# A change to a kernel

A Trainium2 kernel in raw Bass. Each change is traced through the code before it is run; then its result is given, and at the end why.

## The inputs

From the reference program:

~~~python
kernel_name = 'mk_gnn_resnorm_d1_gnn_r8_14d9f1'
_drawn_inputs = setup_inputs
def setup_inputs(seed: int=0):
    np.random.seed(seed)
    _w = jnp.asarray
    def _rec_inputs():
        import jax
        import jax.numpy as jnp
        _gk = jax.random.key(seed)
        x = -0.0006008 + 1.001 * jax.random.normal(jax.random.fold_in(_gk, 1), (6250, 256), jnp.float32)
        src = jax.random.randint(jax.random.fold_in(_gk, 2), (100000,), 0, 6250, jnp.int32)
        dst = jax.random.randint(jax.random.fold_in(_gk, 3), (100000,), 0, 6250, jnp.int32)
        _o = jnp.argsort(dst, stable=True)
        src = src[_o]
        dst = dst[_o]
        return (x, src, dst)
    x, src, dst = _rec_inputs()
    def _L0_gnn_setup():
        import jax, jax.numpy as jnp
        import numpy as np
        N_NODES = 1250
        N_EDGES = 40000
        D = 256
        key = jax.random.key(seed)
        k1, k2, k3, k4, k5 = jax.random.split(key, 5)
        x = jax.random.normal(k1, (N_NODES, D), dtype=jnp.float32)
        src = jax.random.randint(k2, (N_EDGES,), 0, N_NODES, dtype=jnp.int32)
        dst = jax.random.randint(k3, (N_EDGES,), 0, N_NODES, dtype=jnp.int32)
        s = 1.0 / np.sqrt(D)
        theta_w = jax.random.uniform(k4, (D, D), jnp.float32, -s, s)
        theta_b = jnp.zeros((D,), jnp.float32)
        phi_w = jax.random.uniform(k5, (D, D), jnp.float32, -s, s)
        phi_b = jnp.zeros((D,), jnp.float32)
        return {'x': x, 'src': src, 'dst': dst, 'theta_w': theta_w, 'theta_b': theta_b, 'phi_w': phi_w, 'phi_b': phi_b}
    _L0_gnn_all = _L0_gnn_setup()
    _L0_gnn_in = {k: v for k, v in _L0_gnn_all.items() if k in ('theta_w', 'theta_b', 'phi_w', 'phi_b')}
    del _L0_gnn_all
    return {'x': x, 'src': src, 'dst': dst, 'L0_gnn_theta_w': _L0_gnn_in['theta_w'], 'L0_gnn_theta_b': _L0_gnn_in['theta_b'], 'L0_gnn_phi_w': _L0_gnn_in['phi_w'], 'L0_gnn_phi_b': _L0_gnn_in['phi_b']}
def setup_inputs(seed=0):
    import zlib
    import numpy as np
    out = dict(_drawn_inputs(seed))
    spreads = {'L0_gnn_theta_b': (0.0, 0.1), 'L0_gnn_phi_b': (0.0, 0.1)}
    factors = {}
    for name, (base, spread) in spreads.items():
        noise = np.random.default_rng([zlib.crc32(name.encode()), seed]).standard_normal(out[name].shape)
        drawn = base * np.exp(spread * noise) if base else spread * noise
        out[name] = jnp.asarray(drawn.astype(out[name].dtype))
    for name, factor in factors.items():
        out[name] = (out[name] * factor).astype(out[name].dtype)
    return out
~~~

## The kernel

This version passes the check below. Parts that the changes do not touch are left out, as marked.

~~~python
from contextlib import ExitStack
import concourse.bass as bass
from concourse import mybir
P = 128
ALU = mybir.AluOpType
ACT = mybir.ActivationFunctionType
F32 = mybir.dt.float32
BF16 = mybir.dt.bfloat16
I32 = mybir.dt.int32
AX_X = mybir.AxisListType.X
FLT_MAX = 3.4028234663852886e38
EPS = 1e-5
CHUNK = 7
GROUPS = (5, 4, 4, 4)
QUARTER = 4
def build(nc, x, xt, src, dst, theta_t, phi_t, theta_b, phi_b, out):
    N, D = x.shape
    E = src.shape[0]
    NT = (N + P - 1) // P
    KC = D // P
    STEPS = (E + P - 1) // P
    U = sum(GROUPS)
    NG = len(GROUPS)
    START = [sum(GROUPS[:g]) for g in range(NG)]
    TURNS = STEPS // U
    FULL_P = E // STEPS
    REST = E - FULL_P * STEPS
    MIX = 3
    EARLY = MIX * U
    CONVERT = 3
    BESIDE = EARLY // CONVERT
    COUNT = (TURNS - BESIDE - MIX) // 2
    LAST = TURNS - BESIDE - 3 * MIX - COUNT
    MIX_AT, COUNT_AT, LAST_AT = BESIDE, BESIDE + 3 * MIX, BESIDE + 3 * MIX + COUNT
    GATHERED = TURNS - MIX
    A_BESIDE, A_MIX = 2, 3
    A_LOOP = A_BESIDE * BESIDE + A_MIX * MIX
    CHUNKS = NT // CHUNK
    assert STEPS % U == 0 and NT % CHUNK == 0 and CHUNKS % 2 == 1 and D % P == 0 and FULL_P == P - 1
    assert BESIDE + MIX + 2 * COUNT == TURNS and LAST > 0 and NT - CHUNK <= A_LOOP <= NT
    ACC0 = (0, 4, 0, 4)
    OUT_TURNS = (NT - 1) // (4 * QUARTER)
    assert OUT_TURNS * 4 * QUARTER == NT - 1
    LAST_ROWS = N - (NT - 1) * P
    FAR = 1 << 20
    with ExitStack() as ctx:
        def sb(name, shape, dt=F32):
            return ctx.enter_context(nc.sbuf_tensor(name, shape, dt))
        def ps(name, shape):
            return ctx.enter_context(nc.psum_tensor(name, shape, F32))
        def sem(name):
            return ctx.enter_context(nc.semaphore(name))
        b_table = nc.dram_tensor("b_table", (NT * P, D), F32).ap()
        runmax = nc.dram_tensor("runmax", (P * STEPS, D), F32).ap()
# ... lines 55 to 61 left out
        x_sb = early[:, 0:NT, :]
        a_sb = sb("a_sb", [P, NT, D])
        rows = sb("rows", [P, U, D])
        hist = sb("hist", [P, U, D])
        idx = sb("idx", [P, STEPS + 2 * U], I32)
# ... lines 67 to 79 left out
        part = sb("part", [P, 1])
        ident = sb("ident", [P, P])
        ones = sb("ones", [P, P])
        below = sb("below", [P, NT])
        zero_b = sb("zero_b", [P, P], BF16)
        small = sb("small", [P, 16])
# ... lines 86 to 90 left out
        counts = sb("counts", [P, P])
        csum = sb("csum", [P, P])
        ends = sb("ends", [P, P])
        end_row = sb("end_row", [P, NT], I32)
        has = sb("has", [P, NT])
# ... lines 96 to 102 left out
        dwin = hist_flat[:, 0:STEPS + 2].bitcast(I32)
# ... lines 104 to 110 left out
        ps_a = ps("ps_a", [P, 2, D])
        ps_h = ps("ps_h", [P, 2, D])
        b_psum = [acc[:, 0, :], acc[:, 2, :], acc[:, 4, :], acc[:, 6, :], ps_t[:, 0, :], ps_b[:, 0, :],
                  ps_a[:, 0, :]]
        assert len(b_psum) == CHUNK
        s_w = sem("weights_loaded")
        s_xt = [sem(f"xt_chunk_loaded{h}") for h in range(2)]
        s_at = [sem(f"xt_tile_loaded{j}") for j in range(A_MIX)]
        s_idx = sem("src_loaded")
        s_dst = sem("dst_loaded")
        s_bias = sem("bias_loaded")
        s_x = sem("x_loaded")
        s_iota = sem("iotas_made")
        s_diff = sem("diff_made")
        s_bmm = sem("b_tile_in_psum")
        s_bev = sem("b_tile_evacuated")
        s_bout = [sem(f"b_chunk_written{h}") for h in range(2)]
        s_prep = sem("prep_steps")
        s_pad = sem("pads_cleared")
# ... lines 130 to 146 left out
        s_hotused = sem("one_hots_used")
        s_csum = sem("counts_summed")
        s_before = sem("edges_before_tiles")
        s_ends = sem("last_edges_by_tile")
        s_turned = sem("last_edges_and_counts_turned")
# ... lines 152 to 165 left out
        def a_tile(j):
            return CHUNK + j
        block = ctx.enter_context(nc.Block())
        @block.sync
        def _(sp):
            by_chunk = xt.rearrange("(c j) p k n -> c p j (k n)", j=CHUNK)
            xt_flat = xt_sb[:].rearrange("p j k n -> p j (k n)")
            table = b_table.rearrange("(c j p) d -> c p j d", j=CHUNK, p=P)
            def load(c, h):
                sp.dma_start(xt_flat[:, h * CHUNK:(h + 1) * CHUNK], by_chunk[c]).then_inc(s_xt[h], 16)
            def load_at(c, h):
                sp.dma_start(xt_flat[:, h * CHUNK:(h + 1) * CHUNK],
                             by_chunk[bass.ds(c, 1)].rearrange("a p j n -> p (a j) n")).then_inc(s_xt[h], 16)
            def store_at(c, h):
                sp.dma_start(table[bass.ds(c, 1)].rearrange("a p j d -> p (a j) d"),
                             rows[:, h * CHUNK:(h + 1) * CHUNK, :]).then_inc(s_bout[h], 16)
            sp.dma_start(theta_sb[:], theta_t.rearrange("(c p) d -> p c d", p=P)).then_inc(s_w, 16)
            load(0, 0)
            sp.dma_start(diff_sb[:], phi_t.rearrange("(c p) d -> p c d", p=P)).then_inc(s_w, 16)
            load(1, 1)
            sp.wait_ge(s_bmm, CHUNK)
            load(2, 0)
            sp.wait_ge(s_bev, CHUNK)
            sp.dma_start(table[0], rows[:, 0:CHUNK, :]).then_inc(s_bout[0], 16)
            with sp.Fori(1, (CHUNKS - 1) // 2) as m:
                sp.wait_ge(s_bmm, m * 2 * CHUNK)
                load_at(m * 2 + 1, 1)
                sp.wait_ge(s_bev, m * 2 * CHUNK)
                store_at(m * 2 - 1, 1)
                sp.wait_ge(s_bmm, m * 2 * CHUNK + CHUNK)
                load_at(m * 2 + 2, 0)
                sp.wait_ge(s_bev, m * 2 * CHUNK + CHUNK)
                store_at(m * 2, 0)
            sp.wait_ge(s_bev, (CHUNKS - 1) * CHUNK)
            sp.dma_start(table[CHUNKS - 2], rows[:, CHUNK:2 * CHUNK, :]).then_inc(s_bout[1], 16)
            sp.wait_ge(s_bmm, (CHUNKS - 1) * CHUNK)
            for j in range(A_MIX):
                t = j if j < A_BESIDE else A_BESIDE * BESIDE + j
                sp.dma_start(xt_flat[:, a_tile(j)], xt[t].rearrange("p k n -> p (k n)")).then_inc(s_at[j], 16)
            sp.wait_ge(s_bev, NT)
            sp.dma_start(table[CHUNKS - 1], rows[:, 0:CHUNK, :]).then_inc(s_bout[0], 16)
            def maxima_out(turn):
                for g, n in enumerate(GROUPS):
                    sp.wait_ge(s_copied[g], turn + 1)
                    sp.dma_start(runmax_by_p[:, bass.ds(turn * U + START[g], n), :],
                                 hist[:, START[g]:START[g] + n, :]).then_inc(s_hout[g], 16)
            def next_tiles(done, first, n):
                sp.wait_ge(s_amm, done)
                for j in range(n):
                    sp.dma_start(xt_flat[:, a_tile(j):a_tile(j) + 1],
                                 xt[bass.ds(first + j, 1)].rearrange("a p k n -> p a (k n)")
                                 ).then_inc(s_at[j], 16)
            A_PRE = NT - A_LOOP
            with sp.Fori(0, BESIDE) as i:
                maxima_out(i)
                next_tiles(i * A_BESIDE + (A_PRE + A_BESIDE), i * A_BESIDE + A_BESIDE, A_BESIDE)
            with sp.Fori(0, MIX) as i:
                maxima_out(i * 3 + MIX_AT)
                maxima_out(i * 3 + (MIX_AT + 1))
                maxima_out(i * 3 + (MIX_AT + 2))
                next_tiles(i * A_MIX + (A_PRE + A_BESIDE * BESIDE + A_MIX),
                           i * A_MIX + (A_BESIDE * BESIDE + A_MIX), A_MIX)
            sp.wait_ge(s_fold, COUNT_AT * U)
            full = x[0:(NT - 1) * P].rearrange("(t p) d -> p t d", p=P)
            sp.dma_start(x_sb[:, 0:NT - 1, :], full).then_inc(s_x, 16)
            sp.wait_ge(s_pad, 2)
            sp.dma_start(x_sb[0:LAST_ROWS, NT - 1, :], x[(NT - 1) * P:N]).then_inc(s_x, 16)
            with sp.Fori(COUNT_AT, TURNS) as turn:
                maxima_out(turn)
            out_tiles = out[0:(NT - 1) * P].rearrange("(t p) d -> p t d", p=P)
            with sp.Fori(0, OUT_TURNS) as c:
# ... lines 237 to 246 left out
        def _(pool):
            nc.gpsimd.iota(cols_i[:], pattern=[[1, P]], base=0, channel_multiplier=0).then_inc(s_iota, 1)
            nc.gpsimd.iota(part_i[:], pattern=[[1, 1]], base=0, channel_multiplier=1).then_inc(s_iota, 1)
            nc.gpsimd.iota(pos_i, pattern=[[1, STEPS]], base=0, channel_multiplier=0).then_inc(s_iota, 1)
            pool.wait_ge(s_idx, 32)
            for m in range(MIX):
                for s in range(U):
                    k = (MIX_AT + 3 * m + 1) * U + s
                    pool.indirect_dma_start(
                        out=early[:, m * U + s, :], out_offset=None, in_=x,
                        in_offset=bass.IndirectOffsetOnAxis(ap=idx[:, k:k + 1], axis=0)
                    ).then_inc(s_xrows, 16)
            pool.wait_ge(s_bout[0], 16 * (CHUNKS + 1) // 2)
            pool.wait_ge(s_bout[1], 16 * (CHUNKS // 2))
            with pool.Fori(0, GATHERED) as i:
                for g, n in enumerate(GROUPS):
                    pool.wait_ge(s_stage[g], i + 1)
                    pool.nop(nofuse=True)
                    for s in range(START[g], START[g] + n):
                        pool.indirect_dma_start(
                            out=rows[:, s, :], out_offset=None, in_=b_table,
                            in_offset=bass.IndirectOffsetOnAxis(ap=stage[:, s:s + 1], axis=0)
                        ).then_inc(s_got[g], 16)
            for g in range(NG):
                pool.wait_ge(s_hout[g], 16 * TURNS)
            pool.wait_ge(s_masked, 1)
            pool.indirect_dma_start(
                out=fix[:], out_offset=None, in_=runmax,
                in_offset=bass.IndirectOffsetOnAxis(ap=fix_row[:], axis=0),
                bounds_check=E - 1, oob_is_err=False).then_inc(s_fixin, 16)
            pool.wait_ge(s_fixed, 1)
            pool.indirect_dma_start(
                out=runmax, out_offset=bass.IndirectOffsetOnAxis(ap=fix_row[:], axis=0), in_=fix[:],
                in_offset=None, bounds_check=E - 1, oob_is_err=False).then_inc(s_fixout, 16)
            pool.wait_ge(s_fixout, 16)
            for t in range(NT):
                turn, q = divmod(t // QUARTER, 4)
                if turn and t % QUARTER == 0:
                    pool.wait_ge(s_end[q], 16 * QUARTER * turn)
                pool.indirect_dma_start(
                    out=a_sb[:, t, :], out_offset=None, in_=runmax,
                    in_offset=bass.IndirectOffsetOnAxis(ap=end_row[:, t:t + 1], axis=0),
                    compute_op=ALU.add).then_inc(s_end[q], 16)
        @block.scalar
        def _(act):
            act.wait_ge(s_pad, 1)
            act.dma_start(idx[0:FULL_P, 0:STEPS],
                          src[0:FULL_P * STEPS].rearrange("(p k) -> p k", k=STEPS)).then_inc(s_idx, 16)
            act.dma_start(idx[FULL_P:P, 0:REST],
                          src[FULL_P * STEPS:E].rearrange("(p k) -> p k", p=1)).then_inc(s_idx, 16)
            act.dma_start(dwin[0:FULL_P, 1:STEPS + 1],
                          dst[0:FULL_P * STEPS].rearrange("(p k) -> p k", k=STEPS)).then_inc(s_dst, 16)
            act.dma_start(dwin[FULL_P:P, 1:REST + 1],
                          dst[FULL_P * STEPS:E].rearrange("(p k) -> p k", p=1)).then_inc(s_dst, 16)
            ends_of_runs = dst[0:FULL_P * STEPS].rearrange("(p k) -> p k", k=STEPS)
            with nc.allow_non_contiguous_dma(reason="one number per partition"):
                act.dma_start(dwin[1:P, 0:1], ends_of_runs[:, STEPS - 1:STEPS]).then_inc(s_dst, 16)
                starts = dst[STEPS:FULL_P * STEPS].rearrange("(p k) -> p k", k=STEPS)
                act.dma_start(dwin[0:FULL_P - 1, STEPS + 1:STEPS + 2], starts[:, 0:1]).then_inc(s_dst, 16)
                act.dma_start(dwin[FULL_P - 1:FULL_P, STEPS + 1:STEPS + 2],
                              dst[FULL_P * STEPS:FULL_P * STEPS + 1].rearrange("(p k) -> p k", p=1)
                              ).then_inc(s_dst, 16)
            act.dma_start(bias[:], theta_b.rearrange("(a d) -> a d", a=1).broadcast_to([P, D])).then_inc(s_bias, 16)
            act.dma_start(bias2[:], phi_b.rearrange("(a d) -> a d", a=1).broadcast_to([P, D])).then_inc(s_bias, 16)
            def evacuate(base, h):
                for j in range(CHUNK):
                    act.wait_ge(s_bmm, base + j + 1)
                    nc.scalar.copy(rows[:, h * CHUNK + j, :], b_psum[j]).then_inc(s_bev, 1)
            evacuate(0, 0)
            evacuate(CHUNK, 1)
            act.wait_ge(s_bout[0], 16)
            evacuate(2 * CHUNK, 0)
            with act.Fori(2, (CHUNKS - 1) // 2 + 1) as m:
                for h in (1, 0):
                    act.wait_ge(s_bout[h], m * 16 - 16 * h)
                    evacuate(m * 2 * CHUNK - h * CHUNK, h)
            act.wait_ge(s_const, 1)
            def maxima_copy(turn, g, first):
                act.wait_ge(s_fold, turn * U + (START[g] + GROUPS[g]))
                if not first:
                    act.wait_ge(s_hout[g], turn * 16)
                nc.scalar.copy(hist[:, START[g]:START[g] + GROUPS[g] - 1, :],
                               acc[:, ACC0[g]:ACC0[g] + GROUPS[g] - 1, :]).then_inc(s_copied[g], 1)
            def transposed(i, r):
                act.wait_ge(s_ct, i * CONVERT + (r + 1))
                nc.scalar.copy(conv_t[:].rearrange("p k n -> p (k n)"), ps_t[:, 0, :]).then_inc(s_cte, 1)
            def converted(i, r):
                act.wait_ge(s_cb, i * CONVERT + (r + 1))
                act.nop(nofuse=True)
                nc.scalar.copy(early[:, bass.ds(i * CONVERT + r, 1), :].rearrange("p a d -> p (a d)"),
                               ps_b[:, 0, :]).then_inc(s_cbe, 1)
            def beside(i, first):
                if first:
                    act.wait_ge(s_xrows, 16 * EARLY)
                else:
                    act.wait_ge(s_ct, i * CONVERT)
                    act.nop(nofuse=True)
                nc.scalar.copy(conv_in[:], early[:, bass.ds(i * CONVERT, CONVERT), :]).then_inc(s_cin, 1)
                for g in range(NG):
                    maxima_copy(i, g, first)
                    if g > 0:
                        converted(i, g - 1)
                    if g < CONVERT:
                        transposed(i, g)
# ... lines 351 to 357 left out
            for g in range(NG):
                act.wait_ge(s_hout[g], 16 * TURNS)
            def deviation(quarters, first, tiles):
                act.wait_ge(s_var, quarters + 1)
                these = slice(first, first + tiles)
                nc.scalar.activation(sd[:, these], meanvar[:, these, 1], ACT.Sqrt,
                                     bias=eps[:, 0:1]).then_inc(s_sd, 1)
            def normalise(quarters, first, tiles, slot):
                act.wait_ge(s_scale, quarters + 1)
                for j in range(tiles):
                    nc.scalar.activation(hist[:, slot + j, :], hist[:, slot + j, :], ACT.Identity,
                                         scale=rstd[:, first + j:first + j + 1],
                                         bias=shift[:, first + j:first + j + 1]).then_inc(s_norm, 1)
# ... lines 371 to 375 left out
            normalise(4 * OUT_TURNS, 0, 1, U - 1)
        @block.tensor
        def _(pe):
            def table(base, h, first):
                for j in range(CHUNK):
                    if not first:
                        pe.wait_ge(s_bev, base - CHUNK + j + 1)
                    for k in range(KC):
                        mm = pe.matmul(b_psum[j], xt_sb[:, h * CHUNK + j, k, :], diff_sb[:, k, :],
                                       start=(k == 0), stop=(k == KC - 1))
                    mm.then_inc(s_bmm, 1)
            pe.wait_ge(s_diff, 1)
            pe.wait_ge(s_xt[0], 16)
            table(0, 0, True)
            with pe.Fori(1, (CHUNKS - 1) // 2 + 1) as m:
                for h in (1, 0):
                    pe.wait_ge(s_xt[h], m * 16 + 16 * (1 - h))
                    table(m * 2 * CHUNK - h * CHUNK, h, False)
            A_PRE = NT - A_LOOP
            def a_product(done, slot):
                pe.wait_ge(s_aev, done)
                for k in range(KC):
                    mm = pe.matmul(ps_a[:, 0, :], xt_sb[:, slot, k, :], theta_sb[:, k, :],
                                   start=(k == 0), stop=(k == KC - 1))
                mm.then_inc(s_amm, 1)
            pe.wait_ge(s_bev, NT)
            for t in range(A_LOOP, NT):
                k0 = t - A_LOOP
# ... lines 404 to 410 left out
            pe.wait_ge(s_const, 1)
            pe.matmul(ps_b[:, 0, 0:P], ones[:], diag[:], start=True, stop=True).then_inc(s_flags, 1)
            pe.matmul(ps_h[0:NT, 0, 0:P], zero_b[:, 0:NT], zero_b[:], start=True, stop=False,
                      skip_group_check=True)
            pe.wait_ge(s_const, 2)
            def count(share):
                pe.wait_ge(s_hot, share + 1)
                for s in range(U):
                    mm = pe.matmul(ps_h[0:NT, 0, 0:P], hot_hi[:, s, :], hot_lo[:, s, :],
                                   start=False, stop=False, skip_group_check=True)
                mm.then_inc(s_hotused, 1)
            def convert(i, r, first):
                if not first or r:
# ... lines 424 to 434 left out
            def beside(i, first):
                for j in range(A_BESIDE):
                    pe.wait_ge(s_at[j], i * 16 + 16)
                    a_product(i * A_BESIDE + (A_PRE + j), a_tile(j))
                    if j == 0:
                        pe.wait_ge(s_cin, i + 1)
                        for r in range(CONVERT):
                            convert(i, r, first)
                count(i)
# ... lines 444 to 446 left out
            with pe.Fori(0, MIX) as i:
                for j in range(A_MIX):
                    pe.wait_ge(s_at[j], i * 16 + (16 + 16 * BESIDE * (j < A_BESIDE)))
                    a_product(i * A_MIX + (A_PRE + A_BESIDE * BESIDE + j), a_tile(j))
                count(i + BESIDE)
            with pe.Fori(BESIDE + MIX, TURNS) as share:
                count(share)
            pe.matmul(ps_h[0:NT, 0, 0:P], zero_b[:, 0:NT], zero_b[:], start=False, stop=True,
                      skip_group_check=True).then_inc(s_hotused, 1)
            pe.wait_ge(s_aev, NT)
            pe.wait_ge(s_csum, 1)
            pe.matmul(ps_a[0:NT, 0, 0:1], below[0:NT, :], csum[0:NT, P - 1:P], start=True,
                      stop=True).then_inc(s_before, 1)
            pe.wait_ge(s_ends, 2)
            pe.transpose(ps_a[:, 0, 0:NT], ends[0:NT, :], ident[0:NT, 0:NT]).then_inc(s_turned, 1)
            pe.transpose(ps_h[:, 0, 0:NT], counts[0:NT, :], ident[0:NT, 0:NT]).then_inc(s_turned, 1)
            pe.wait_ge(s_cbe, EARLY)
            pe.wait_ge(s_fold, STEPS)
# ... lines 465 to 472 left out
        def _(dve):
            prep = [0]
            def then(ins):
                prep[0] += 1
                ins.then_inc(s_prep, 1)
                dve.wait_ge(s_prep, prep[0])
            nc.vector.memset(idx[:], 0)
            nc.vector.memset(dwin, -1).then_inc(s_pad, 1)
            dve.wait_ge(s_w, 32)
            nc.vector.tensor_tensor(diff_sb[:], diff_sb[:], theta_sb[:], ALU.subtract).then_inc(s_diff, 1)
            dve.wait_ge(s_idx, 32)
            for g, n in enumerate(GROUPS):
                nc.vector.tensor_copy(stage[:, START[g]:START[g] + n],
                                      idx[:, START[g]:START[g] + n]).then_inc(s_stage[g], 1)
            dve.wait_ge(s_iota, 3)
            nc.vector.tensor_copy(cols[:], cols_i[:])
# ... lines 489 to 521 left out
            dve.wait_ge(s_bias, 32)
            nc.vector.tensor_tensor(bias[:], bias[:], bias2[:], ALU.add).then_inc(s_const, 1)
            dve.wait_ge(s_const, 1)
            A_PRE = NT - A_LOOP
            def a_out(done, tile):
                dve.wait_ge(s_amm, done + 1)
                nc.vector.tensor_tensor(tile, ps_a[:, 0, :], bias[:], ALU.add).then_inc(s_aev, 1)
            for t in range(A_LOOP, NT):
                a_out(t - A_LOOP, a_sb[:, t, :])
            dve.wait_ge(s_flags, 1)
            then(nc.vector.tensor_scalar(carry_on[:], ps_b[:, 0, 0:P], -2.0, 1.0, ALU.mult, ALU.add))
            nc.vector.tensor_scalar(carry_on[:], carry_on[:], FLT_MAX, None, ALU.mult).then_inc(s_const, 1)
            def fold_turn(turn, gathered, ahead, first, early_at=None):
                if not first:
                    dve.wait_ge(s_fold, turn * U)
                nc.vector.tensor_copy(reset_now[:], reset[:, bass.ds(turn * U, U)]).then_inc(s_reset, 1)
                dve.wait_ge(s_reset, turn + 1)
                for g, n in enumerate(GROUPS):
                    if early_at is None:
                        dve.wait_ge(s_got[g], gathered * (16 * n) + 16 * n)
                    if g >= 2:
                        dve.wait_ge(s_copied[g - 2], turn + 1)
                    elif not first:
                        dve.wait_ge(s_copied[g + 2], turn)
                    for s in range(n):
                        k = START[g] + s
                        former = acc[:, ACC0[g] + s - 1, :] if s else hist[:, (k - 1) % U, :]
                        new = acc[:, ACC0[g] + s, :] if s < n - 1 else hist[:, k, :]
                        if early_at is None:
                            row = rows[:, k, :]
                        else:
                            row = early[:, bass.ds(early_at + k, 1), :].rearrange("p a d -> p (a d)")
                        if s == n - 1 and not first:
                            dve.wait_ge(s_hout[g], turn * 16)
                        if not first or k:
                            dve.wait_ge(s_fold, turn * U + k)
                        nc.vector.scalar_tensor_tensor(new, former, reset_now[:, k:k + 1], row,
                                                       ALU.min, ALU.max).then_inc(s_fold, 1)
                    if early_at is None:
                        dve.wait_ge(s_fold, turn * U + (START[g] + n))
                        nc.vector.tensor_copy(stage[:, START[g]:START[g] + n],
                                              idx[:, bass.ds((turn + ahead) * U + START[g], n)]
                                              ).then_inc(s_stage[g], 1)
            def one_hots(share, first):
                if not first:
                    dve.wait_ge(s_hotused, share)
                nc.vector.tensor_tensor(hot_hi[:], cols_b[:, 0:NT].unsqueeze(1).broadcast_to([P, U, NT]),
                                        hi[:, bass.ds(share * U, U)].unsqueeze(2).broadcast_to([P, U, NT]),
                                        ALU.is_equal)
                nc.vector.tensor_tensor(hot_lo[:], cols_b[:].unsqueeze(1).broadcast_to([P, U, P]),
                                        lo[:, bass.ds(share * U, U)].unsqueeze(2).broadcast_to([P, U, P]),
                                        ALU.is_equal).then_inc(s_hot, 1)
            def a_at(t):
                return a_sb[:, bass.ds(t, 1), :].rearrange("p a d -> p (a d)")
            def beside(i, first):
                fold_turn(i, i, 1, first)
                for j in range(A_BESIDE):
                    a_out(i * A_BESIDE + (A_PRE + j), a_at(i * A_BESIDE + j))
                    if j == 0:
                        one_hots(i, first)
            beside(0, True)
            with dve.Fori(1, BESIDE) as i:
                beside(i, False)
            with dve.Fori(0, MIX) as i:
                def a_mix(j):
                    a_out(i * A_MIX + (A_PRE + A_BESIDE * BESIDE + j), a_at(i * A_MIX + (A_BESIDE * BESIDE + j)))
                fold_turn(i * 3 + MIX_AT, i * 2 + BESIDE, 2, False)
                a_mix(0)
                dve.wait_ge(s_cbe, EARLY)
                fold_turn(i * 3 + (MIX_AT + 1), None, None, False, early_at=i * U)
                a_mix(1)
                one_hots(i + BESIDE, False)
                fold_turn(i * 3 + (MIX_AT + 2), i * 2 + (BESIDE + 1), 1, False)
                a_mix(2)
            nc.vector.memset(x_sb[96:P, NT - 1, :], 0.0).then_inc(s_pad, 1)
            with dve.Fori(0, COUNT) as i:
                fold_turn(i + COUNT_AT, i + (BESIDE + 2 * MIX), 1, False)
                for r in range(2):
                    one_hots(i * 2 + (BESIDE + MIX + r), False)
            dve.wait_ge(s_hotused, TURNS + 1)
            nc.vector.tensor_copy(counts[0:NT, :], ps_h[0:NT, 0, 0:P]).then_inc(s_ends, 1)
            nc.vector.tensor_tensor_scan(csum[0:NT, :], ones[0:NT, :], ps_h[0:NT, 0, 0:P], 0.0, ALU.mult,
                                         ALU.add).then_inc(s_csum, 1)
            dve.wait_ge(s_csum, 1)
            dve.wait_ge(s_before, 1)
            then(nc.vector.tensor_scalar(small[0:NT, 7:8], ps_a[0:NT, 0, 0:1], -1.0, None, ALU.add))
            nc.vector.tensor_scalar(ends[0:NT, :], csum[0:NT, :], small[0:NT, 7:8], 0.0, ALU.add,
                                    ALU.max).then_inc(s_ends, 1)
            dve.wait_ge(s_turned, 2)
            nc.vector.tensor_copy(end_row[:], ps_a[:, 0, 0:NT])
            then(nc.vector.tensor_scalar(has[:], ps_h[:, 0, 0:NT], 0.5, 2.0, ALU.is_gt, ALU.mult))
            then(nc.vector.tensor_scalar(has[:], has[:], 1.0, FLT_MAX, ALU.subtract, ALU.mult))
            def mask(t):
                nc.vector.tensor_scalar(a_at(t), a_at(t), has[:, bass.ds(t, 1)], None, ALU.min)
            MASKED = NT // LAST
            assert MASKED * LAST == NT
            with dve.Fori(0, LAST) as i:
                fold_turn(i + LAST_AT, i + (GATHERED - LAST), 1, False)
                for j in range(MASKED):
                    mask(i * MASKED + j)
            nc.vector.memset(small[:, 8:9], 0.0).then_inc(s_masked, 1)
            dve.wait_ge(s_lastt, 1)
            for k in range(KC):
                nc.vector.tensor_tensor_scan(scanned[:, k, 1:P + 1], carry_on[:], ps_t[:, 0, k * P:(k + 1) * P],
                                             -FLT_MAX, ALU.min, ALU.max).then_inc(s_scan, 1)
            dve.wait_ge(s_carry, 1)
            dve.wait_ge(s_fixin, 16)
            nc.vector.tensor_tensor(fix[:], fix[:], ps_b[:, 0, :], ALU.max).then_inc(s_fixed, 1)
            def drop_infinite(o, y, ready_sem, ready):
                dve.wait_ge(ready_sem, ready)
                nc.vector.scalar_tensor_tensor(y, y, FLT_MAX, y, ALU.is_le, ALU.mult).then_inc(s_o, 1)
            def statistics(o, y, xs, z, first, tiles, written_sem, written):
                if written_sem is not None:
                    dve.wait_ge(written_sem, written)
                dve.wait_ge(s_o, o)
                nc.vector.scalar_tensor_tensor(z, y, 0.0, xs, ALU.max, ALU.add).then_inc(s_o, 1)
                dve.wait_ge(s_o, o + 1)
                for j in range(tiles):
# ... lines 640 to 645 left out
            def scales(quarters, o, first, tiles):
                these = slice(first, first + tiles)
                dve.wait_ge(s_sd, quarters + 1)
                nc.vector.reciprocal(rstd[:, these], sd[:, these]).then_inc(s_o, 1)
                dve.wait_ge(s_o, o + 1)
                nc.vector.scalar_tensor_tensor(shift[:, these], meanvar[:, these, 0], -1.0, rstd[:, these],
                                               ALU.mult, ALU.mult).then_inc(s_scale, 1)
            PER_QUARTER = 2 + 2 * QUARTER
            dve.wait_ge(s_x, 32)
            for g in range(NG):
                dve.wait_ge(s_hout[g], 16 * TURNS)
            def out_turn(c, first):
                for q in range(4):
                    o = c * (4 * PER_QUARTER) + (q * PER_QUARTER - (q > 0))
                    tiles = bass.ds(c * 4 * QUARTER + q * QUARTER, QUARTER)
                    z = hist[:, q * QUARTER:(q + 1) * QUARTER, :]
                    drop_infinite(o, a_sb[:, tiles, :], s_end[q], (c + 1) * (16 * QUARTER))
                    if q:
                        scales(c * 4 + (q - 1), o + 1, (q - 1) * QUARTER, QUARTER)
                    statistics(o + (2 if q else 1), a_sb[:, tiles, :], x_sb[:, tiles, :], z, q * QUARTER, QUARTER,
                               None if first else s_out[q], c * 16)
                scales(c * 4 + 3, c * (4 * PER_QUARTER) + (4 * PER_QUARTER - 1), 3 * QUARTER, QUARTER)
# ... lines 668 to 674 left out
_INS = ["x", "xt", "src", "dst", "theta_t", "phi_t", "theta_b", "phi_b"]
def kernel(x, src, dst, L0_gnn_theta_w, L0_gnn_theta_b, L0_gnn_phi_w, L0_gnn_phi_b):
# ... lines 677 to 692 left out
    for name in _INS:
        a = np.ascontiguousarray(arrays[name])
        ins[f"in_{name}"] = a
        args.append(nc.dram_tensor(f"in_{name}", a.shape, mybir.dt.from_np(a.dtype), kind="ExternalInput").ap())
    out = nc.dram_tensor("out", (n, d), F32, kind="ExternalOutput").ap()
# ... lines 698 to 701 left out
~~~

## The check

Each version is built for the chip and then run in the instruction-level simulator with its race detector on. The run must end, and the outputs must be finite and agree with the reference within bounds. A version can fail by a data race, a semaphore race, a deadlock, NaN or inf, wrong values, a read of memory that it has not written, or a refusal by the build. The simulator fills memory that was never written with NaN and refuses most reads of bytes that still belong to an earlier tile.

## Change 1, to the kernel above

~~~diff
--- before.py
+++ after.py
@@ -11,6 +11,7 @@
 FLT_MAX = 3.4028234663852886e38
 EPS = 1e-5
 CHUNK = 7
+PARTS = (4, 3)
 GROUPS = (5, 4, 4, 4)
 QUARTER = 4
 def build(nc, x, xt, src, dst, theta_t, phi_t, theta_b, phi_b, out):
@@ -26,18 +27,24 @@
     FULL_P = E // STEPS
     REST = E - FULL_P * STEPS
     MIX = 3
+    MIX_TURNS = 5
     EARLY = MIX * U
     CONVERT = 3
     BESIDE = EARLY // CONVERT
-    COUNT = (TURNS - BESIDE - MIX) // 2
-    LAST = TURNS - BESIDE - 3 * MIX - COUNT
-    MIX_AT, COUNT_AT, LAST_AT = BESIDE, BESIDE + 3 * MIX, BESIDE + 3 * MIX + COUNT
+    MIX_SHARES = 3
+    COUNT = (TURNS - BESIDE - MIX_SHARES * MIX) // 2
+    LAST = TURNS - BESIDE - MIX_TURNS * MIX - COUNT
+    MIX_AT, COUNT_AT = BESIDE, BESIDE + MIX_TURNS * MIX
+    LAST_AT = COUNT_AT + COUNT
     GATHERED = TURNS - MIX
     A_BESIDE, A_MIX = 2, 3
     A_LOOP = A_BESIDE * BESIDE + A_MIX * MIX
     CHUNKS = NT // CHUNK
     assert STEPS % U == 0 and NT % CHUNK == 0 and CHUNKS % 2 == 1 and D % P == 0 and FULL_P == P - 1
-    assert BESIDE + MIX + 2 * COUNT == TURNS and LAST > 0 and NT - CHUNK <= A_LOOP <= NT
+    assert BESIDE + MIX_SHARES * MIX + 2 * COUNT == TURNS and LAST > 1 and sum(PARTS) == CHUNK and NT - CHUNK <= A_LOOP <= NT
+    X_TILES = 4
+    X_LOADS = (NT - 1) // X_TILES
+    assert X_LOADS * X_TILES == NT - 1 and X_LOADS < COUNT + LAST
     ACC0 = (0, 4, 0, 4)
     OUT_TURNS = (NT - 1) // (4 * QUARTER)
     assert OUT_TURNS * 4 * QUARTER == NT - 1
@@ -114,7 +121,7 @@
                   ps_a[:, 0, :]]
         assert len(b_psum) == CHUNK
         s_w = sem("weights_loaded")
-        s_xt = [sem(f"xt_chunk_loaded{h}") for h in range(2)]
+        s_xt = [[sem(f"xt_chunk_loaded{h}_{part}") for part in range(2)] for h in range(2)]
         s_at = [sem(f"xt_tile_loaded{j}") for j in range(A_MIX)]
         s_idx = sem("src_loaded")
         s_dst = sem("dst_loaded")
@@ -171,31 +178,45 @@
             by_chunk = xt.rearrange("(c j) p k n -> c p j (k n)", j=CHUNK)
             xt_flat = xt_sb[:].rearrange("p j k n -> p j (k n)")
             table = b_table.rearrange("(c j p) d -> c p j d", j=CHUNK, p=P)
-            def load(c, h):
-                sp.dma_start(xt_flat[:, h * CHUNK:(h + 1) * CHUNK], by_chunk[c]).then_inc(s_xt[h], 16)
-            def load_at(c, h):
-                sp.dma_start(xt_flat[:, h * CHUNK:(h + 1) * CHUNK],
-                             by_chunk[bass.ds(c, 1)].rearrange("a p j n -> p (a j) n")).then_inc(s_xt[h], 16)
+            def tiles_of(part):
+                return slice(PARTS[0] * part, PARTS[0] + PARTS[1] * part)
+            def load(c, h, part):
+                at = tiles_of(part)
+                sp.dma_start(xt_flat[:, h * CHUNK + at.start:h * CHUNK + at.stop],
+                             by_chunk[c][:, at]).then_inc(s_xt[h][part], 16)
+            def load_at(c, h, part):
+                at = tiles_of(part)
+                sp.dma_start(xt_flat[:, h * CHUNK + at.start:h * CHUNK + at.stop],
+                             by_chunk[bass.ds(c, 1), :, at].rearrange("a p j n -> p (a j) n")
+                             ).then_inc(s_xt[h][part], 16)
             def store_at(c, h):
                 sp.dma_start(table[bass.ds(c, 1)].rearrange("a p j d -> p (a j) d"),
                              rows[:, h * CHUNK:(h + 1) * CHUNK, :]).then_inc(s_bout[h], 16)
             sp.dma_start(theta_sb[:], theta_t.rearrange("(c p) d -> p c d", p=P)).then_inc(s_w, 16)
-            load(0, 0)
             sp.dma_start(diff_sb[:], phi_t.rearrange("(c p) d -> p c d", p=P)).then_inc(s_w, 16)
-            load(1, 1)
+            sp.wait_ge(s_pad, 1)
+            sp.dma_start(idx[0:FULL_P, 0:STEPS],
+                         src[0:FULL_P * STEPS].rearrange("(p k) -> p k", k=STEPS)).then_inc(s_idx, 16)
+            sp.dma_start(idx[FULL_P:P, 0:REST],
+                         src[FULL_P * STEPS:E].rearrange("(p k) -> p k", p=1)).then_inc(s_idx, 16)
+            for c in range(2):
+                for part in range(2):
+                    load(c, c, part)
+            sp.wait_ge(s_bmm, PARTS[0])
+            load(2, 0, 0)
             sp.wait_ge(s_bmm, CHUNK)
-            load(2, 0)
+            load(2, 0, 1)
             sp.wait_ge(s_bev, CHUNK)
             sp.dma_start(table[0], rows[:, 0:CHUNK, :]).then_inc(s_bout[0], 16)
             with sp.Fori(1, (CHUNKS - 1) // 2) as m:
-                sp.wait_ge(s_bmm, m * 2 * CHUNK)
-                load_at(m * 2 + 1, 1)
-                sp.wait_ge(s_bev, m * 2 * CHUNK)
-                store_at(m * 2 - 1, 1)
-                sp.wait_ge(s_bmm, m * 2 * CHUNK + CHUNK)
-                load_at(m * 2 + 2, 0)
-                sp.wait_ge(s_bev, m * 2 * CHUNK + CHUNK)
-                store_at(m * 2, 0)
+                for h in (1, 0):
+                    before = m * 2 * CHUNK - CHUNK * h
+                    sp.wait_ge(s_bmm, before + PARTS[0])
+                    load_at(m * 2 + (2 - h), h, 0)
+                    sp.wait_ge(s_bmm, before + CHUNK)
+                    load_at(m * 2 + (2 - h), h, 1)
+                    sp.wait_ge(s_bev, before + CHUNK)
+                    store_at(m * 2 - h, h)
             sp.wait_ge(s_bev, (CHUNKS - 1) * CHUNK)
             sp.dma_start(table[CHUNKS - 2], rows[:, CHUNK:2 * CHUNK, :]).then_inc(s_bout[1], 16)
             sp.wait_ge(s_bmm, (CHUNKS - 1) * CHUNK)
@@ -220,17 +241,19 @@
                 maxima_out(i)
                 next_tiles(i * A_BESIDE + (A_PRE + A_BESIDE), i * A_BESIDE + A_BESIDE, A_BESIDE)
             with sp.Fori(0, MIX) as i:
-                maxima_out(i * 3 + MIX_AT)
-                maxima_out(i * 3 + (MIX_AT + 1))
-                maxima_out(i * 3 + (MIX_AT + 2))
+                for q in range(MIX_TURNS):
+                    maxima_out(i * MIX_TURNS + (MIX_AT + q))
                 next_tiles(i * A_MIX + (A_PRE + A_BESIDE * BESIDE + A_MIX),
                            i * A_MIX + (A_BESIDE * BESIDE + A_MIX), A_MIX)
             sp.wait_ge(s_fold, COUNT_AT * U)
-            full = x[0:(NT - 1) * P].rearrange("(t p) d -> p t d", p=P)
-            sp.dma_start(x_sb[:, 0:NT - 1, :], full).then_inc(s_x, 16)
-            sp.wait_ge(s_pad, 2)
+            sp.wait_ge(s_pad, 3)
             sp.dma_start(x_sb[0:LAST_ROWS, NT - 1, :], x[(NT - 1) * P:N]).then_inc(s_x, 16)
-            with sp.Fori(COUNT_AT, TURNS) as turn:
+            by_load = x[0:(NT - 1) * P].rearrange("(c t p) d -> c p t d", p=P, t=X_TILES)
+            with sp.Fori(0, X_LOADS) as i:
+                maxima_out(i + COUNT_AT)
+                sp.dma_start(x_sb[:, bass.ds(i * X_TILES, X_TILES), :],
+                             by_load[bass.ds(i, 1)].rearrange("a p t d -> p (a t) d")).then_inc(s_x, 16)
+            with sp.Fori(COUNT_AT + X_LOADS, TURNS) as turn:
                 maxima_out(turn)
             out_tiles = out[0:(NT - 1) * P].rearrange("(t p) d -> p t d", p=P)
             with sp.Fori(0, OUT_TURNS) as c:
@@ -251,7 +274,7 @@
             pool.wait_ge(s_idx, 32)
             for m in range(MIX):
                 for s in range(U):
-                    k = (MIX_AT + 3 * m + 1) * U + s
+                    k = (MIX_AT + MIX_TURNS * m + 1) * U + s
                     pool.indirect_dma_start(
                         out=early[:, m * U + s, :], out_offset=None, in_=x,
                         in_offset=bass.IndirectOffsetOnAxis(ap=idx[:, k:k + 1], axis=0)
@@ -289,11 +312,8 @@
                     compute_op=ALU.add).then_inc(s_end[q], 16)
         @block.scalar
         def _(act):
-            act.wait_ge(s_pad, 1)
-            act.dma_start(idx[0:FULL_P, 0:STEPS],
-                          src[0:FULL_P * STEPS].rearrange("(p k) -> p k", k=STEPS)).then_inc(s_idx, 16)
-            act.dma_start(idx[FULL_P:P, 0:REST],
-                          src[FULL_P * STEPS:E].rearrange("(p k) -> p k", p=1)).then_inc(s_idx, 16)
+            act.wait_ge(s_pad, 2)
+            act.wait_ge(s_w, 32)
             act.dma_start(dwin[0:FULL_P, 1:STEPS + 1],
                           dst[0:FULL_P * STEPS].rearrange("(p k) -> p k", k=STEPS)).then_inc(s_dst, 16)
             act.dma_start(dwin[FULL_P:P, 1:REST + 1],
@@ -376,8 +396,10 @@
             normalise(4 * OUT_TURNS, 0, 1, U - 1)
         @block.tensor
         def _(pe):
-            def table(base, h, first):
+            def table(base, h, loaded, first):
                 for j in range(CHUNK):
+                    if j in (0, PARTS[0]):
+                        pe.wait_ge(s_xt[h][j > 0], loaded)
                     if not first:
                         pe.wait_ge(s_bev, base - CHUNK + j + 1)
                     for k in range(KC):
@@ -385,12 +407,10 @@
                                        start=(k == 0), stop=(k == KC - 1))
                     mm.then_inc(s_bmm, 1)
             pe.wait_ge(s_diff, 1)
-            pe.wait_ge(s_xt[0], 16)
-            table(0, 0, True)
+            table(0, 0, 16, True)
             with pe.Fori(1, (CHUNKS - 1) // 2 + 1) as m:
                 for h in (1, 0):
-                    pe.wait_ge(s_xt[h], m * 16 + 16 * (1 - h))
-                    table(m * 2 * CHUNK - h * CHUNK, h, False)
+                    table(m * 2 * CHUNK - h * CHUNK, h, m * 16 + 16 * (1 - h), False)
             A_PRE = NT - A_LOOP
             def a_product(done, slot):
                 pe.wait_ge(s_aev, done)
@@ -448,8 +468,8 @@
                 for j in range(A_MIX):
                     pe.wait_ge(s_at[j], i * 16 + (16 + 16 * BESIDE * (j < A_BESIDE)))
                     a_product(i * A_MIX + (A_PRE + A_BESIDE * BESIDE + j), a_tile(j))
-                count(i + BESIDE)
-            with pe.Fori(BESIDE + MIX, TURNS) as share:
+                    count(i * MIX_SHARES + (BESIDE + j))
+            with pe.Fori(BESIDE + MIX_SHARES * MIX, TURNS) as share:
                 count(share)
             pe.matmul(ps_h[0:NT, 0, 0:P], zero_b[:, 0:NT], zero_b[:], start=False, stop=True,
                       skip_group_check=True).then_inc(s_hotused, 1)
@@ -476,8 +496,11 @@
                 prep[0] += 1
                 ins.then_inc(s_prep, 1)
                 dve.wait_ge(s_prep, prep[0])
-            nc.vector.memset(idx[:], 0)
-            nc.vector.memset(dwin, -1).then_inc(s_pad, 1)
+            nc.vector.memset(idx[96:P, REST:STEPS], 0)
+            nc.vector.memset(idx[:, STEPS:], 0).then_inc(s_pad, 1)
+            nc.vector.memset(dwin[96:P, REST:], -1)
+            nc.vector.memset(dwin[:, 0:1], -1)
+            nc.vector.memset(dwin[:, STEPS + 1:STEPS + 2], -1).then_inc(s_pad, 1)
             dve.wait_ge(s_w, 32)
             nc.vector.tensor_tensor(diff_sb[:], diff_sb[:], theta_sb[:], ALU.subtract).then_inc(s_diff, 1)
             dve.wait_ge(s_idx, 32)
@@ -531,7 +554,7 @@
             dve.wait_ge(s_flags, 1)
             then(nc.vector.tensor_scalar(carry_on[:], ps_b[:, 0, 0:P], -2.0, 1.0, ALU.mult, ALU.add))
             nc.vector.tensor_scalar(carry_on[:], carry_on[:], FLT_MAX, None, ALU.mult).then_inc(s_const, 1)
-            def fold_turn(turn, gathered, ahead, first, early_at=None):
+            def fold_turn(turn, gathered, ahead, first, early_at=None, aside={}):
                 if not first:
                     dve.wait_ge(s_fold, turn * U)
                 nc.vector.tensor_copy(reset_now[:], reset[:, bass.ds(turn * U, U)]).then_inc(s_reset, 1)
@@ -562,6 +585,8 @@
                         nc.vector.tensor_copy(stage[:, START[g]:START[g] + n],
                                               idx[:, bass.ds((turn + ahead) * U + START[g], n)]
                                               ).then_inc(s_stage[g], 1)
+                    if g in aside:
+                        aside[g]()
             def one_hots(share, first):
                 if not first:
                     dve.wait_ge(s_hotused, share)
@@ -574,51 +599,60 @@
             def a_at(t):
                 return a_sb[:, bass.ds(t, 1), :].rearrange("p a d -> p (a d)")
             def beside(i, first):
-                fold_turn(i, i, 1, first)
-                for j in range(A_BESIDE):
+                def tile(j):
                     a_out(i * A_BESIDE + (A_PRE + j), a_at(i * A_BESIDE + j))
-                    if j == 0:
-                        one_hots(i, first)
+                assert A_BESIDE == 2
+                fold_turn(i, i, 1, first, aside={0: lambda: tile(0), 1: lambda: one_hots(i, first),
+                                                 3: lambda: tile(1)})
             beside(0, True)
             with dve.Fori(1, BESIDE) as i:
                 beside(i, False)
             with dve.Fori(0, MIX) as i:
-                def a_mix(j):
+                def tile_and_share(j):
                     a_out(i * A_MIX + (A_PRE + A_BESIDE * BESIDE + j), a_at(i * A_MIX + (A_BESIDE * BESIDE + j)))
-                fold_turn(i * 3 + MIX_AT, i * 2 + BESIDE, 2, False)
-                a_mix(0)
+                    one_hots(i * MIX_SHARES + (BESIDE + j), False)
+                assert A_MIX == MIX_SHARES == MIX_TURNS - 2 and MIX_TURNS == 5
+                fold_turn(i * 5 + MIX_AT, i * 4 + BESIDE, 2, False)
                 dve.wait_ge(s_cbe, EARLY)
-                fold_turn(i * 3 + (MIX_AT + 1), None, None, False, early_at=i * U)
-                a_mix(1)
-                one_hots(i + BESIDE, False)
-                fold_turn(i * 3 + (MIX_AT + 2), i * 2 + (BESIDE + 1), 1, False)
-                a_mix(2)
+                fold_turn(i * 5 + (MIX_AT + 1), None, None, False, early_at=i * U)
+                for q in range(3):
+                    fold_turn(i * 5 + (MIX_AT + 2 + q), i * 4 + (BESIDE + 1 + q), 1, False,
+                              aside={2: lambda: tile_and_share(q)})
             nc.vector.memset(x_sb[96:P, NT - 1, :], 0.0).then_inc(s_pad, 1)
             with dve.Fori(0, COUNT) as i:
-                fold_turn(i + COUNT_AT, i + (BESIDE + 2 * MIX), 1, False)
-                for r in range(2):
-                    one_hots(i * 2 + (BESIDE + MIX + r), False)
-            dve.wait_ge(s_hotused, TURNS + 1)
-            nc.vector.tensor_copy(counts[0:NT, :], ps_h[0:NT, 0, 0:P]).then_inc(s_ends, 1)
-            nc.vector.tensor_tensor_scan(csum[0:NT, :], ones[0:NT, :], ps_h[0:NT, 0, 0:P], 0.0, ALU.mult,
-                                         ALU.add).then_inc(s_csum, 1)
-            dve.wait_ge(s_csum, 1)
-            dve.wait_ge(s_before, 1)
-            then(nc.vector.tensor_scalar(small[0:NT, 7:8], ps_a[0:NT, 0, 0:1], -1.0, None, ALU.add))
-            nc.vector.tensor_scalar(ends[0:NT, :], csum[0:NT, :], small[0:NT, 7:8], 0.0, ALU.add,
-                                    ALU.max).then_inc(s_ends, 1)
-            dve.wait_ge(s_turned, 2)
-            nc.vector.tensor_copy(end_row[:], ps_a[:, 0, 0:NT])
-            then(nc.vector.tensor_scalar(has[:], ps_h[:, 0, 0:NT], 0.5, 2.0, ALU.is_gt, ALU.mult))
-            then(nc.vector.tensor_scalar(has[:], has[:], 1.0, FLT_MAX, ALU.subtract, ALU.mult))
+                def share(r):
+                    one_hots(i * 2 + (BESIDE + MIX_SHARES * MIX + r), False)
+                fold_turn(i + COUNT_AT, i + (BESIDE + (MIX_TURNS - 1) * MIX), 1, False,
+                          aside={1: lambda: share(0), 3: lambda: share(1)})
+            def sum_counts():
+                dve.wait_ge(s_hotused, TURNS + 1)
+                nc.vector.tensor_copy(counts[0:NT, :], ps_h[0:NT, 0, 0:P]).then_inc(s_ends, 1)
+                nc.vector.tensor_tensor_scan(csum[0:NT, :], ones[0:NT, :], ps_h[0:NT, 0, 0:P], 0.0, ALU.mult,
+                                             ALU.add).then_inc(s_csum, 1)
+            def find_ends():
+                dve.wait_ge(s_csum, 1)
+                dve.wait_ge(s_before, 1)
+                then(nc.vector.tensor_scalar(small[0:NT, 7:8], ps_a[0:NT, 0, 0:1], -1.0, None, ALU.add))
+                nc.vector.tensor_scalar(ends[0:NT, :], csum[0:NT, :], small[0:NT, 7:8], 0.0, ALU.add,
+                                        ALU.max).then_inc(s_ends, 1)
+            def by_node():
+                dve.wait_ge(s_turned, 2)
+                nc.vector.tensor_copy(end_row[:], ps_a[:, 0, 0:NT])
+                then(nc.vector.tensor_scalar(has[:], ps_h[:, 0, 0:NT], 0.5, 2.0, ALU.is_gt, ALU.mult))
+                then(nc.vector.tensor_scalar(has[:], has[:], 1.0, FLT_MAX, ALU.subtract, ALU.mult))
+            fold_turn(LAST_AT, GATHERED - LAST, 1, False, aside={1: sum_counts, 2: find_ends, 3: by_node})
             def mask(t):
                 nc.vector.tensor_scalar(a_at(t), a_at(t), has[:, bass.ds(t, 1)], None, ALU.min)
-            MASKED = NT // LAST
-            assert MASKED * LAST == NT
-            with dve.Fori(0, LAST) as i:
-                fold_turn(i + LAST_AT, i + (GATHERED - LAST), 1, False)
-                for j in range(MASKED):
-                    mask(i * MASKED + j)
+            MASKED = NT // (LAST - 1)
+            with dve.Fori(0, LAST - 1) as i:
+                def masks(these):
+                    for j in these:
+                        mask(i * MASKED + j)
+                fold_turn(i + (LAST_AT + 1), i + (GATHERED - LAST + 1), 1, False,
+                          aside={0: lambda: masks(range(0, MASKED // 2)),
+                                 2: lambda: masks(range(MASKED // 2, MASKED))})
+            for t in range(MASKED * (LAST - 1), NT):
+                nc.vector.tensor_scalar(a_sb[:, t, :], a_sb[:, t, :], has[:, t:t + 1], None, ALU.min)
             nc.vector.memset(small[:, 8:9], 0.0).then_inc(s_masked, 1)
             dve.wait_ge(s_lastt, 1)
             for k in range(KC):
@@ -651,7 +685,7 @@
                 nc.vector.scalar_tensor_tensor(shift[:, these], meanvar[:, these, 0], -1.0, rstd[:, these],
                                                ALU.mult, ALU.mult).then_inc(s_scale, 1)
             PER_QUARTER = 2 + 2 * QUARTER
-            dve.wait_ge(s_x, 32)
+            dve.wait_ge(s_x, 16 * (X_LOADS + 1))
             for g in range(NG):
                 dve.wait_ge(s_hout[g], 16 * TURNS)
             def out_turn(c, first):
~~~

### Trace

1. The hunks in order:
 - Constants: `PARTS`, `MIX_TURNS`, `MIX_SHARES`, `COUNT`, `LAST`, `COUNT_AT`, `LAST_AT`, `X_TILES`, `X_LOADS`, asserts.
 - `s_xt` becomes four semaphores.
 - Sync: chunk loads are split 4+3 tiles, the `idx` loads move here behind `s_pad` 1, and the store loop is rewritten.
 - Sync: `maxima_out` runs five turns per mix, and x arrives in 12 loads plus the last tile.
 - Pool: the early gather index changes.
 - Scalar: the dst loads wait for `s_pad` 2 and `s_w` 32.
 - Tensor: `table` waits per part, and the mix runs three counts.
 - Vector: the memsets are narrowed, `fold_turn` gets `aside`, and tiles, one-hots, end finding and masks move inside turns. The `s_x` total changes.

2. Constants. N=6250, E=100000 give NT=49, STEPS=782, U=17, TURNS=46, FULL_P=127, REST=686, EARLY=51, BESIDE=17. COUNT=(46-17-9)/2=10 and LAST=46-17-15-10=4. MIX_AT=17, COUNT_AT=32, LAST_AT=42, GATHERED=43, A_LOOP=43, A_PRE=6, CHUNKS=7, X_LOADS=12. Asserts: 17+9+20=46, 4>1, 12·4=48, 12<14. All hold.

3. Does every byte of `idx` have a writer? Partitions 0..126 columns 0..781 and partition 127 columns 0..685 come by DMA. Partition 127 columns 686..781 come from `idx[96:P, REST:STEPS]`, and columns 782..815 from the second memset, which carries `s_pad` 1. The DMAs overlap the first memset on 96..126, and they wait on `s_pad` 1, carried by a later instruction of the same FIFO engine. Vector and pool readers wait for `s_idx` 32. Closed.

4. `dwin`, 784 columns. Column 0 is memset, then partitions 1..127 are loaded. Columns 1..782 of partitions 0..126 are loaded. Partition 127 has 1..686 loaded and 687..783 memset. Column 783 is memset everywhere, then 0..126 loaded. Scalar waits for `s_pad` 2 before all of them. Full coverage.

5. Do two memsets of `dwin` collide? `dwin[96:P, REST:]` and `dwin[:, STEPS+1:STEPS+2]` both write column 783 of partitions 96..127, with no wait between. Both are Vector writes of -1; the Trainium skill's SBUF/Vector material calls the Vector queue strict FIFO, and its page "VectorE: DVE Perf Modes" reports stale data only for a read after a write. Neither order nor overlap can change the bytes. It is the one unguarded overlap, and remains a small risk.

6. Chunk loads. `load(2,0,0)` waits `s_bmm` 4, so tiles 0..3 of chunk 0 have been consumed; `load(2,0,1)` waits 7. Loop m=1, h=1: before=7, waits 11 then 14, loads chunk 3, waits `s_bev` 14, stores chunk 1. h=0: before=14, waits 18 and 21, loads chunk 4, stores chunk 2. m=2: before=21 and 28, loads 5 and 6, stores 3 and 4. The tail stores 5 and 6.

7. `table` waits: m=1 gives 16 (h=1) and 32 (h=0), m=3 gives 48 and 64. The loads per half-0 semaphore are chunks 0,2,4,6, or 64; per half 1, 48. Each new increment is issued only after matmuls that followed the earlier wait, so partial counts of two DMAs cannot mix. The `s_bev` waits and scalar's `s_bout` waits are unchanged. The early a-tile loads use slots 7..9 after `s_bmm` 42, when half 1 is finished.

8. Do the new startup waits form a circle? Sync waits `s_pad` 1, which Vector raises with no prior wait. Scalar waits `s_pad` 2, also free, and `s_w` 32, from DMAs issued first. No circle.

9. Beside turn i. After group 0, `tile(0)` waits `s_amm` 2i+7. PE needs `s_aev` 2i+6 (end of turn i-1), `s_at[0]` 16i+16 (sync, after `maxima_out(i-1)` and `s_amm` 2i+6), and `count(i-1)`, fed by one-hots of turn i-1. After group 1, `one_hots(i)` waits `s_hotused` i. Group 3 waits `s_copied[1]` i+1; scalar reaches it through `transposed(i,0)`, which needs the first conversion, after PE's first product. That product needs only completed work. `tile(1)` comes after group 3; its product follows three conversions, whose last scalar work printed is `transposed(i,2)`, after group 2 has folded. The middle of `convert` is left out and untouched. No circle for i=0, 8 or 16.

10. Mix i=0: turns 17..21 with gathered counts 17, none, 18, 19, 20; i=1 starts at turn 22, gathered 21; i=2 ends at turn 31, gathered 28. Staging: turn 17 stages 19 (ahead 2), 19 stages 20, 21 stages 22. Early gathers use turn 17+5m+1, the turn that reads `early_at=i*U`. These match.

11. Mix products and counts: PE product 3i+40+j, then `count(3i+17+j)`; Vector does `a_out` then `one_hots` with the same numbers after group 2 of turns 2..4. `s_at[0]` expects 288 at i=0, which is 1+17 loads. The next tiles are loaded after `maxima_out` of five turns, before Vector needs them at the next iteration's third turn. The lambdas capture `q`, but `aside[g]()` is called at once, so late binding does not bite.

12. Count turns 32..41, gathered 29..38, shares 26..45. Total shares 17+9+20=46. PE's last loop is 26..45.

13. x loads. `x_sb` is `early[:, 0:NT]`; early was last read at turn 28, and sync waits `s_fold` 544. The last tile waits for `s_pad` 3, the memset placed after the mix. Then i=0..11 load tiles 4i..4i+3 with `maxima_out(32+i)`, then turns 44 and 45. `s_x` ends at 16·13=208, the value Vector waits for. No earlier reader appears.

14. Turn 42, gathered 39. `sum_counts` waits `s_hotused` 47; all shares were issued. PE then needs `s_aev` 49=6+34+9, done. `s_csum`, `s_before`, `s_ends` 2, `s_turned` 2 follow in the same order as before, and PE does not wait on later folds for them. PE's two transposes overwrite `ps_a` and `ps_h` only after `s_ends` 2, which follows Vector's reads in FIFO. `then` remains static here, outside any Fori. `has` is waited on before masks.

15. Turns 43..45, gathered 40..42. MASKED=16: i=0 masks 0..15, i=2 masks 32..47, and the tail masks 48. Every tile is masked once, before `s_masked`. The last staging reads columns 782..798, zeroed.

16. Do the asides disturb banks? `acc` keeps its group guards; `ps_a` and `ps_h` alternate through `s_amm`/`s_aev` and `s_hotused`. No new pair is open. Scalar's remaining turns are in left-out, unaltered lines and are not judged.

17. Weighing: every count matches and no circle appears. The riskiest new access is the overlapping pair of `dwin` memsets, closed by the single FIFO Vector queue, equal values, and the final `s_pad` increment. The forecast is a pass.

Verdict before the run: it passes the check (chance of passing: 80 in 100).

### Result

The version failed with a data race.

~~~text
RaceCondition: Single-core race (core 0)
WRITE(hist) without proper synchronization with prior op WRITE(hist) which is DVE instruction #3, but this WRITE is only synchronized with DVE instructions through #0.
Prior Instruction I-1645 : DVE Memset out=[dt.int32@hist_set+418478:[[4352, 32], [1, 98]]] mode=Const constant=4294967295 
Current Instruction I-1647 : DVE Memset out=[dt.int32@hist_set+783:[[4352, 128], [1, 1]]] mode=Const constant=4294967295  update:S[pads_cleared]++1
~~~

## Trying a fix

Step 5 names this pair. In the message, DVE #3 is `dwin[96:P, REST:]` (offset +418478, 98 columns, 686 to 783), and the current write at +783 is `dwin[:, STEPS + 1:STEPS + 2]`. Equal values and queue order supply no wait. Stopping the first at `STEPS + 1` removes the overlap.

~~~diff
--- before.py
+++ after.py
@@ -499,5 +499,5 @@
             nc.vector.memset(idx[96:P, REST:STEPS], 0)
             nc.vector.memset(idx[:, STEPS:], 0).then_inc(s_pad, 1)
-            nc.vector.memset(dwin[96:P, REST:], -1)
+            nc.vector.memset(dwin[96:P, REST:STEPS + 1], -1)
             nc.vector.memset(dwin[:, 0:1], -1)
             nc.vector.memset(dwin[:, STEPS + 1:STEPS + 2], -1).then_inc(s_pad, 1)
~~~

The first memset now writes columns 686 to 782, a run of 97, and only the third writes 783, so no byte of `dwin` is written by two memsets and none loses its writer. The `idx` memsets already split at column 782. The patch adds no wait, so it can close no circle. The risk left is a fault behind this early stop, in the rearranged turns or their left-out neighbours. Chance of passing: 85 in 100.

The patched version passed the check.

The run confirms that without the shared column the check passes, rearranged turns included; the patched version was not run on a chip. The patch cures the fault: it adds no wait and gives up nothing of the change. Limiting the third memset to partitions 0 to 95, with the first left as it was, would also remove the overlap; that form was not run.

## Why change 1 failed

The deciding rule comes from the message: the checker wants two overlapping writes of the Vector engine ordered by a wait or an explicit drain, and program order does not count. Before the change one memset covered all of `dwin`, so no pair existed.

On a chip this pair alone should do no harm: both memsets store -1, so either order leaves the same bytes, and the Trainium skill's PSUM page calls the Vector queue strict FIFO. Not run on a chip.

The trace in hindsight. Step 5 found the exact pair and then closed it wrongly, taking FIFO order and equal values as enough. Those speak to the bytes on a chip, not to the check's race detector, which reported the pair although both memsets write the same constant. The printed code hinted at this: `fold_turn` puts `dve.wait_ge(s_fold, turn * U + k)` between Vector instructions, and `then` waits after its own increment, although all run on one engine. The source was also loosely named: strict FIFO is stated on the PSUM and TensorE pages, while the VectorE page says its DRAIN is not a data-visibility fence. Step 17 repeated the closure.

Step 14 leaned on FIFO as well, where semaphores do the work: the copy out of `ps_h` itself gives the first increment of `s_ends`, Vector waits `s_csum` 1 for the scan that reads `ps_h`, and `then` waits for the read of `ps_a`, both before the instruction that gives the second increment. The patched version leaves those lines alone and passes.

To carry over. When one memset is split into several, intersect the rectangles of every pair on partitions and columns; an overlap with no wait or explicit drain between is a race to this checker, even on one engine and with equal values.
